# A change to a kernel

A Trainium2 kernel in raw Bass. Each change is traced through the code before it is run; then its result is given, and at the end why.

## The inputs

From the reference program:

~~~python
kernel_name = 'mk_lm_tower_d2_tok_ids512_r4_a0b03f'
~~~

The reference program's inputs, by name, type and shape:

~~~text
x: int32 [4, 512]
itok_BS_0_4999: int32 [4, 512]
fside_BS_numeric_value: float32 [4, 512]
mask_BS_i1_0: int32 [4, 512]
L0_tok_event_table: float32 [5000, 128]
L0_tok_value_table: float32 [1250, 128]
L0_tok_w1: float32 [1, 64]
L0_tok_b1: float32 [64]
L0_tok_w2: float32 [64, 128]
L0_tok_b2: float32 [128]
L0_attn_Wq: float32 [128, 128]
L0_attn_bq: float32 [128]
L0_attn_Wk: float32 [128, 128]
L0_attn_bk: float32 [128]
L0_attn_Wv: float32 [128, 128]
L0_attn_bv: float32 [128]
L0_attn_Wo: float32 [128, 128]
L0_attn_bo: float32 [128]
L0_ffn_Wq: float32 [128, 1024]
L0_ffn_bq: float32 [1024]
L0_ffn_keys: float32 [8, 2, 64, 64]
L0_ffn_w_down: float32 [4096, 128]
L0_ffn_w_up: float32 [4096, 128]
L1_attn_w_q: float32 [128, 512]
L1_attn_w_k: float32 [128, 512]
L1_attn_w_v: float32 [128, 512]
L1_attn_w_out: float32 [512, 128]
L1_attn_b_out: float32 [128]
L1_ffn_gate_weight: float32 [128, 16]
L1_ffn_w1: float32 [16, 128, 128]
L1_ffn_b1: float32 [16, 128]
L1_ffn_w2: float32 [16, 128, 128]
L1_ffn_b2: float32 [16, 128]
~~~

## The kernel

This version passes the check below. Parts that the changes do not touch are left out, as marked.

~~~python
import concourse.bass as bass
from concourse import mybir
from contextlib import ExitStack
def tower(nc, x_idx, val_idx, num_rows, mask_idx, event_table, value_table, tok_w1, tok_b1, tok_w2b2,
          a0_wqkv, a0_bqkv, a0_wo, a0_bo, pk_wqT, pk_bq, pk_keys, pk_down, pk_up,
          a1_wq, a1_wk, a1_wv, a1_wo, a1_bo, moe_gate, moe_w1, moe_b1, moe_w2, moe_b2, out):
    F32, BF16, F32R = mybir.dt.float32, mybir.dt.bfloat16, mybir.dt.float32r
    I32, U32 = mybir.dt.int32, mybir.dt.uint32
    ALU, ACT, AX = mybir.AluOpType, mybir.ActivationFunctionType, mybir.AxisListType
    ds = bass.ds
    P = 128
    B, S, D = 4, 512, 128
    TPB = S // P
    NT = B * TPB
    EPS = 1e-5
    HD = tok_w1.shape[0]
    H = 8
    UNITS = H * TPB
    DH0 = D // H
    AUG = 32
    HPG = P // AUG
    DH1 = 64
    NK, TOP = 64, 8
    HK = H * TOP
    NU, NV = 128, 32
    HALF = P // 2
    GT = 16
    GP = HALF // GT
    IG = 4
    NE, CAP = 16, S // 16 * 2
    EP = 32
    EMB = (0, 4, 5, 6)
    GATED = 9
    with ExitStack() as ctx:
        def sb(name, shape, dt=F32):
            return ctx.enter_context(nc.sbuf_tensor(name, shape, dt))
        def sem(name):
            return ctx.enter_context(nc.semaphore(name))
        bank = [ctx.enter_context(nc.psum_tensor(f"bank{i}", [P, 512], F32))[:, :] for i in range(2)]
        quad = ctx.enter_context(nc.psum_tensor("quad", [P, 4, 512], F32))
        bank += [quad[:, i, :] for i in range(4)]
        bank += [ctx.enter_context(nc.psum_tensor(f"bank{i}", [P, 512], F32))[:, :] for i in (6, 7)]
        h = sb("h", [P, NT * D])
        ident = sb("ident", [P, P])
        ones = sb("ones", [P, P])
        mhalf = sb("mhalf", [P, TPB * H])
        phalf = sb("phalf", [P, TPB * H])
        def h_tile(t):
            return h[:, ds(t * D, D)]
# ... lines 50 to 54 left out
        xnT = sb("xnT", [P, S])
# ... lines 56 to 69 left out
        class Scope:
            def __init__(self):
                self.stack = ExitStack()
            def sb(self, name, shape, dt=F32):
                return self.stack.enter_context(nc.sbuf_tensor(name, shape, dt))
            def close(self):
                self.stack.close()
        class AttentionMemory:
            def __init__(self, n, sc, k_parts):
                self.qT = sc.sb(n + "_qT", [P, H, S], F32R)
                self.kT = sc.sb(n + "_kT", [P, k_parts, H, S], F32R)
                self.v = sc.sb(n + "_v", [P, TPB, H, P], F32R)
                self.eT = sc.sb(n + "_eT", [P, 2, 2, TPB, S], F32R)
                self.e = sc.sb(n + "_e", [P, 3, S])
                self.en = sc.sb(n + "_en", [P, 3, S])
                self.negmax = sc.sb(n + "_negmax", [P, 4])
                self.rowsum = sc.sb(n + "_rowsum", [P, 4])
                self.rrec = sc.sb(n + "_rrec", [P, 4])
# ... lines 88 to 110 left out
        sC = Scope()
        relu_in = sC.sb("relu_in", [P, NV, P])
        vals_t = sC.sb("vals", [P, NV * P])
        vals = vals_t[:].rearrange("p (v t) -> p v t", v=NV)
        one_u_t = sC.sb("one_u", [P, NU, HALF], BF16)
        iota_u_t = sC.sb("iota_u", [P, NU, HALF], BF16)
        one_u, iota_u = one_u_t[:], iota_u_t[:]
        one_v = sC.sb("one_v", [P, NV, HALF], BF16)
        w_v = sC.sb("w_v", [P, 3, NV, HALF], BF16)
        iota8 = sC.sb("iota8", [P, 1, TOP])
        wqT_s = vals_t[:, 0:1024].rearrange("p (h d) -> p h d", h=H)
        keys_s = vals_t[:, 1024:2048].rearrange("p (h n) -> p h n", h=H)
        bqb_s = vals_t[:, 2048:3072].rearrange("p (h t) -> p h t", h=H)
        keyw = sC.sb("keyw", [P, H * P])
        keyb = sC.sb("keyb", [P, H * P])
        sc = sC.sb("sc", [P, H, 2, NK])
        m8 = sC.sb("m8", [P, H, 2, TOP])
        i8 = sC.sb("i8", [P, H, 2, TOP], U32)
        i8f = sC.sb("i8f", [P, H, TOP])
        g_sb = sC.sb("g_sb", [P, 2, GT * NV])
# ... lines 131 to 142 left out
        pT = sC.sb("pT", [P, HALF])
        pres = sC.sb("pres", [P, 2, HALF])
        psp = sC.sb("psp", [P, 3, HALF], BF16)
# ... lines 146 to 172 left out
        consts, v_zero = sem("consts_ready"), sem("v0_cleared")
# ... lines 174 to 179 left out
            def __init__(self, n):
                self.var = sem(n + "_var_ready")
                self.rstd = sem(n + "_rstd_ready")
                self.xn = sem(n + "_xn_ready")
                self.ps = sem(n + "_xnT_in_psum")
                self.sb = sem(n + "_xnT_in_sbuf")
# ... lines 186 to 207 left out
        augT_ps, augT_act, augT_dve = sem("augT_in_psum"), sem("augT_by_act"), sem("augT_by_dve")
        p1_ps, p1_hi, p1_lo = sem("proj1_in_psum"), sem("proj1_hi"), sem("proj1_lo")
        bq_b, kw_ps, kw_sb = sem("bq_spread"), sem("keyw_in_psum"), sem("keyw_in_sbuf")
        sc_ps, sc_raw, sc_sb, best, pexp, uvp_rdy = sem("scores_in_psum"), sem("scores_copied"), sem("scores_ready"), sem("best_ready"), sem("pexp"), sem("uvp_ready")
        uvpT_ps, uvpT_sb, onehot = sem("uvpT_in_psum"), sem("uvpT_in_sbuf"), sem("onehot_ready")
        g_cp, vals_pool = sem("g_copied"), sem("vals_by_pool")
        i8f_rdy = sem("second_index_as_float")
        place_rdy, ext_rdy, psp_rdy, third_w = sem("second_place_one_hot"), sem("second_index_picked"), sem("weight_parts_ready"), sem("third_weight_part")
        g_ps, vals_rdy, in_ps, relu_rdy = sem("g_in_psum"), sem("vals_ready"), sem("inner_in_psum"), sem("relu_ready")
        ffn_ps, ffn_add = sem("ffn_in_psum"), sem("ffn_added")
        lg_ps, lg_sb, lg_exp_in, lg_exp, aff_rdy = sem("gate_in_psum"), sem("gate_max"), sem("gate_exp_in"), sem("gate_exp"), sem("aff_ready")
# ... lines 219 to 224 left out
        def _(sp):
# ... lines 226 to 243 left out
            sp.dma_start(wu_t[:], pk_up).then_inc(ld_exp, 16)
            sp.wait_ge(a0.add, B)
            sp.dma_start(vals_t[:, 0:1024], pk_wqT).then_inc(ld_pk, 16)
            sp.dma_start(vals_t[:, 1024:2048], pk_keys).then_inc(ld_pk, 16)
# ... lines 248 to 261 left out
        def _(pool):
# ... lines 263 to 267 left out
            nc.gpsimd.affine_select(out=ident[:], in_=ident[:], compare_op=ALU.not_equal, fill=1.0, base=0,
                                    pattern=[[-1, P]], channel_multiplier=1).then_inc(consts, 1)
            def gather(b):
                for t in range(b * TPB, (b + 1) * TPB):
                    for rows, idx, table in ((ev_rows, idx_e, event_table), (vv_rows, idx_v, value_table)):
                        nc.gpsimd.indirect_dma_start(
                            out=rows[:, t * D:(t + 1) * D], out_offset=None, in_=table,
                            in_offset=bass.IndirectOffsetOnAxis(ap=idx[:, t:t + 1].bitcast(U32), axis=0)).then_inc(gath[b], 16)
            pool.wait_ge(ld_idx, 32)
            gather(0)
            gather(1)
            def rstd_step(ln, i, n):
                pool.wait_ge(ln.var, i + 1)
                nc.gpsimd.tensor_tensor(rstd[:, 0:n], veps[:, 0:n], mhalf[:, 0:n], ALU.pow).then_inc(ln.rstd, 1)
            def normalise(a, b):
                m = a.mem
                for s in range(UNITS):
                    pool.wait_ge(a.rc, b * UNITS + s + 1)
                    if s >= 3:
                        pool.wait_ge(a.tr, b * UNITS + s - 2)
                    nc.gpsimd.tensor_tensor(m.en[:, s % 3, :], m.e[:, s % 3, :],
                                            m.rrec[:, s % 4:s % 4 + 1].to_broadcast([P, S]),
                                            ALU.mult).then_inc(a.nr, 1)
            def powers0(b):
                rstd_step(lnB, b, TPB)
                if isinstance(b, int) and b == 0:
                    gather(2)
                    gather(3)
                pool.wait_ge(sig2, b + 1)
                nc.gpsimd.tensor_tensor(st0[:, 2], st0[:, 1], phalf[:].rearrange("p (j h) -> p j h", j=TPB),
                                        ALU.pow).then_inc(sigma, 1)
# ... lines 299 to 302 left out
            normalise(a0, B - 1)
            pool.wait_ge(a0.add, B)
            nc.gpsimd.iota(iota_u, [[1, NU], [0, HALF]], base=0, channel_multiplier=0,
                           allow_small_or_imprecise_dtypes=True).then_inc(consts, 1)
            nc.gpsimd.iota(iota8[:], [[0, 1], [1, TOP]], base=0, channel_multiplier=0,
                           allow_small_or_imprecise_dtypes=True).then_inc(consts, 1)
            def scores_bias(t):
                for q in range(2):
                    pool.wait_ge(sc_raw, t * 2 + q + 1)
                    part = sc[:, 4 * q:4 * q + 4].rearrange("p h a n -> p (h a n)")
                    nc.gpsimd.tensor_tensor(part, part, keyb[:, q * 512:(q + 1) * 512], ALU.add).then_inc(sc_sb, 1)
            def pick_second(t):
                pool.wait_ge(i8f_rdy, t + 1)
                pool.wait_ge(place_rdy, t + 1)
                nc.gpsimd.tensor_tensor(ext[:, 1].rearrange("p (h k) a -> p h k a", h=H),
                                        ext[:, 1].rearrange("p (h k) a -> p h k a", h=H),
                                        i8f[:].unsqueeze(2).to_broadcast([P, H, TOP, TOP]),
                                        ALU.mult).then_inc(ext_rdy, 1)
            def third_part(t):
                pool.wait_ge(psp_rdy, t + 1)
                for n in range(2):
                    tok = slice(n * HALF // 2, (n + 1) * HALF // 2)
                    nc.gpsimd.tensor_tensor(w_v[:, 2, :, tok], one_v[:, :, tok],
                                            psp[:, 2, tok].unsqueeze(1).to_broadcast([P, NV, HALF // 2]),
                                            ALU.mult).then_inc(third_w, 1)
            def weigh_second(t):
                for c in range(GP):
                    pool.wait_ge(g_cp, t * GP + c + 1)
                    span = slice(HALF + c * GT, HALF + (c + 1) * GT)
                    nc.gpsimd.tensor_tensor(vals[:, :, span], relu_in[:, :, span],
                                            g_sb[:, c % 2, :].rearrange("p (t v) -> p v t", v=NV),
                                            ALU.mult).then_inc(vals_pool, 1)
            rstd_step(lnC, 0, 1)
            scores_bias(0)
            pick_second(0)
            rstd_step(lnC, 1, 1)
            third_part(0)
            scores_bias(1)
            with pool.Fori(0, NT - 2) as t:
                weigh_second(t)
                pick_second(t + 1)
                rstd_step(lnC, t + 2, 1)
                third_part(t + 1)
                scores_bias(t + 2)
            weigh_second(NT - 2)
            pick_second(NT - 1)
            third_part(NT - 1)
            weigh_second(NT - 1)
            rstd_step(lnD, 0, TPB)
            with pool.Fori(0, B - 1) as b:
# ... lines 353 to 358 left out
        def _(act):
            def copy_xnT(ln, i, n=S, src=None, dst=None):
                act.wait_ge(ln.ps, i + 1)
                nc.scalar.copy(xnT[:, 0:n] if dst is None else dst,
                               bank[7][:, 0:n]).then_inc(ln.sb, 1)
            def attention(a, b, next_ln=None):
                m = a.mem
                def exp(s):
                    act.wait_ge(a.mx, b * UNITS + s + 1)
                    if s >= 3:
                        act.wait_ge(a.nr, b * UNITS + s - 2)
                    nc.scalar.activation(m.e[:, s % 3, :], bank[s % 2][:, :], ACT.Exp,
                                         bias=m.negmax[:, s % 4:s % 4 + 1],
                                         accum_out=m.rowsum[:, s % 4:s % 4 + 1]).then_inc(a.ex, 1)
                def expT_hi(s):
                    hd, j = s // TPB, s % TPB
                    act.wait_ge(a.tr, b * UNITS + s + 1)
                    if j == 0 and hd >= 2:
                        act.wait_ge(a.pv, b * UNITS + TPB * (hd - 1))
                    nc.scalar.copy(m.eT[:, hd % 2, 0, :, j * P:(j + 1) * P],
                                   bank[2 + s % 2].rearrange("p (c n) -> p c n", c=TPB)).then_inc(a.hi, 1)
                def outT(g):
                    act.wait_ge(a.pv, b * UNITS + TPB * a.group * (g + 1))
                    nc.scalar.copy(a.oT[:, g, :], bank[4 + g % 2]).then_inc(a.ots, 1)
                for s in range(UNITS + 9):
                    if s < UNITS:
                        exp(s)
                    if 0 <= s - 3 < UNITS:
                        expT_hi(s - 3)
                    done = s - 8
                    if done > 0 and done % (TPB * a.group) == 0:
                        outT(done // (TPB * a.group) - 1)
                    if s == UNITS + 4 and next_ln is not None:
                        copy_xnT(next_ln, b + 1)
# ... lines 393 to 396 left out
            def heads0(b):
                act.wait_ge(qkv_sb, b * TPB + TPB)
                nc.scalar.square(k2, k4).then_inc(squares, 1)
                nc.scalar.copy(ka[:, :, :, 0:DH0], k4)
                act.wait_ge(dev_rdy, b + 1)
                nc.scalar.square(dev2, dev).then_inc(squares, 1)
                nc.scalar.square(q2, q4).then_inc(squares, 1)
                act.drain()
                act.wait_ge(k_aug_rdy, b + 1)
                nc.scalar.copy(k_st[:, :, :, 0, :].bitcast(F32R), k_aug[:].unsqueeze(2).to_broadcast([P, TPB * H, 2, AUG])).then_inc(st_hi, 1)
                act.wait_ge(v_zero, 1)
                for a in range(HPG):
                    last = nc.scalar.copy(mB.v[:, :, a:H:HPG, a * AUG:a * AUG + DH0],
                                          qkv0[:, :, 2 * D:].rearrange("p j (g a d) -> p j g a d", a=HPG, d=DH0)[:, :, :, a, :])
                last.then_inc(v0_hi, 1)
                for n in range(H):
                    act.wait_ge(augT_ps, b * 2 * H + n + 1)
                    nc.scalar.copy(mB.kT[:, 0, n, :], bank[n % 4][:, :]).then_inc(augT_act, 1)
                    if n == 3:
                        act.wait_ge(nf, b + 1)
                        nc.scalar.activation(st0[:, 6], st0[:, 5], ACT.Exp, scale=-1.0).then_inc(enf, 1)
                act.wait_ge(aug, b + 1)
                nc.scalar.copy(q_st[:, :, 0:2, :].bitcast(F32R), q_aug[:].unsqueeze(2).to_broadcast([P, TPB * H, 2, AUG])).then_inc(st_hi, 1)
                for n in range(0, H, 2):
                    act.wait_ge(augT_ps, b * 2 * H + H + n + 1)
                    nc.scalar.copy(mB.qT[:, n, :], bank[n % 4][:, :]).then_inc(augT_act, 1)
            copy_xnT(lnB, 0)
            heads0(0)
            with act.Fori(0, B - 1) as b:
                attention(a0, b, lnB)
                heads0(b + 1)
            attention(a0, B - 1)
            for n, (dst, src) in enumerate(((keyw, 0), (keyw, 1), (keyb, 2), (keyb, 3))):
                act.wait_ge(kw_ps, n + 1)
                nc.scalar.copy(dst[:, (src % 2) * 512:(src % 2) * 512 + 512], bank[src][:, :]).then_inc(kw_sb, 1)
            def relu_inner(t):
                if not (isinstance(t, int) and t == 0):
                    act.wait_ge(vals_rdy, t * GP)
                    act.wait_ge(vals_pool, t * GP)
                for g in range(NV // IG):
                    act.wait_ge(in_ps, t * (NV // IG) + g + 1)
                    nc.scalar.activation(relu_in[:, IG * g:IG * g + IG, :],
                                         bank[g % 2][:, :].rearrange("p (v t) -> p v t", v=IG),
                                         ACT.Relu).then_inc(relu_rdy, 1)
            def softmax_exp(t):
                act.wait_ge(best, t + 1)
                nc.scalar.activation(pe_[:], pe_[:], ACT.Exp).then_inc(pexp, 1)
            def copy_xnT_tile(t):
                if not (isinstance(t, int) and t == 0):
                    act.wait_ge(in_ps, t * (NV // IG))
                copy_xnT(lnC, t, P)
            def copy_uvpT(t):
                act.wait_ge(uvpT_ps, t + 1)
                for dst, c in ((uT, 1), (vT, 2), (pT, 3)):
                    for q in range(2):
                        last = nc.scalar.copy(dst[q * HALF:(q + 1) * HALF, :],
                                              bank[7][q * HALF:(q + 1) * HALF,
                                                      c * P + q * HALF:c * P + (q + 1) * HALF])
                last.then_inc(uvpT_sb, 1)
            def copy_scores(t):
                if not (isinstance(t, int) and t == 0):
                    act.wait_ge(best, t)
                for q in range(2):
                    act.wait_ge(sc_ps, t * 2 + q + 1)
                    nc.scalar.copy(sc[:, 4 * q:4 * q + 4].rearrange("p h a n -> p (h a n)"),
                                   bank[q][:, :]).then_inc(sc_raw, 1)
            def second_index(t):
                act.wait_ge(best, t + 1)
                if not (isinstance(t, int) and t == 0):
                    act.wait_ge(ext_rdy, t)
                nc.scalar.copy(i8f[:], i8[:, :, 1, :]).then_inc(i8f_rdy, 1)
            def copy_weights(t):
                for c in range(GP):
                    act.wait_ge(g_ps, t * GP + c + 1)
                    if c >= 2:
                        act.wait_ge(vals_pool, t * GP + c - 1)
                    nc.scalar.copy(g_sb[:, c % 2, :], quad[:, 2 * (c % 2) + 1, :]).then_inc(g_cp, 1)
            copy_xnT_tile(0)
            copy_scores(0)
            relu_inner(0)
# ... lines 477 to 495 left out
            def heads1(b):
                for n in range(2 * H + TPB):
                    act.wait_ge(p1_ps, b * (2 * H + TPB) + n + 1)
                    src = bank[n % 4][:, :]
                    if n < H:
                        nc.scalar.mul(mD.qT[:, n, :], src, a1.scale).then_inc(p1_hi, 1)
                    elif n < 2 * H:
                        nc.scalar.copy(mD.kT[:, 0, n - H, :], src).then_inc(p1_hi, 1)
                    else:
                        nc.scalar.copy(mD.v[:, n - 2 * H, :, 0:DH1],
                                       src.rearrange("p (h d) -> p h d", h=H)).then_inc(p1_hi, 1)
            copy_xnT(lnD, 0)
            heads1(0)
# ... lines 509 to 512 left out
            for b in range(B):
                act.wait_ge(lnE.ps, b + 1)
                nc.scalar.copy(xnT[:], bank[7][:, :])
                nc.scalar.copy(xnT_all[:, b * S:(b + 1) * S], bank[7][:, :]).then_inc(lnE.sb, 1)
            act.wait_ge(lg_exp_in, 1)
            nc.scalar.activation(logit, logit, ACT.Exp).then_inc(lg_exp, 1)
            def gelu(b, e):
                act.wait_ge(hid_ps, b * NE + e + 1)
                if isinstance(b, int) and b == 0 and e < 2:
                    pass
                else:
                    act.wait_ge(y_ps, b * NE + e - 1)
                nc.scalar.activation(hidT[:, e % 2, :], bank[e % 2][:, :], ACT.Gelu_apprx_tanh,
                                     bias=b1e[:, e:e + 1]).then_inc(hid_sb, 1)
            def keep_y0(e):
                act.wait_ge(y_ps, e + 1)
                nc.scalar.copy(y0[:, e, :], bank[2 + e % 2]).then_inc(y0_sb, 1)
            gelu(0, 0)
            act.wait_ge(affT_ps, 1)
# ... lines 532 to 543 left out
        def _(dve):
            V = nc.vector
            def ln_stats(ln, first, n):
                for j in range(n):
                    V.bn_stats(stats[:, j, :], h_tile(first + j))
                dve.drain()
                for j in range(n):
                    V.bn_aggr(mv[:, j, :], stats[:, j, :])
                dve.drain()
                V.tensor_scalar(veps[:, 0:n], mv[:, 0:n, 1], EPS, None, ALU.add).then_inc(ln.var, 1)
            def ln_scale(ln, i, first, n):
                if ln is lnE and i:
                    dve.wait_ge(ln.ps, i)
                dve.wait_ge(ln.rstd, i + 1)
                for j in range(n):
                    last = V.tensor_scalar(xn[:, j, :], h_tile(first + j), mv[:, j, 0:1], rstd[:, j:j + 1],
                                           ALU.subtract, ALU.mult)
                last.then_inc(ln.xn, 1)
            def layer_norm(ln, i, first, n):
                ln_stats(ln, first, n)
                ln_scale(ln, i, first, n)
            def attention(a, b, next_ln=None):
                m = a.mem
                def rowmax(s):
                    dve.wait_ge(a.qk, b * UNITS + s + 1)
                    V.tensor_reduce(m.negmax[:, s % 4:s % 4 + 1], bank[s % 2][:, :], AX.X, ALU.max,
                                    negate=True).then_inc(a.mx, 1)
                def invert(s):
                    dve.wait_ge(a.ex, b * UNITS + s + 1)
                    if s >= 4:
                        dve.wait_ge(a.nr, b * UNITS + s - 3)
                    V.reciprocal(m.rrec[:, s % 4:s % 4 + 1], m.rowsum[:, s % 4:s % 4 + 1]).then_inc(a.rc, 1)
                def expT_lo(s):
                    hd, j = s // TPB, s % TPB
                    dve.wait_ge(a.hi, b * UNITS + s + 1)
                    part = m.eT[:, hd % 2, :, :, j * P:(j + 1) * P]
                    V.tensor_tensor(part[:, 1], bank[2 + s % 2].rearrange("p (c n) -> p c n", c=TPB),
                                    part[:, 0].bitcast(F32), ALU.subtract).then_inc(a.lo, 1)
                for s in range(UNITS + 4):
                    if s < UNITS:
                        rowmax(s)
                    if 0 <= s - 1 < UNITS:
                        invert(s - 1)
                    if 0 <= s - 4 < UNITS:
                        expT_lo(s - 4)
                    if s == UNITS and next_ln is not None:
                        ln_stats(next_ln, (b + 1) * TPB, TPB)
                    if s == UNITS + 2 and next_ln is not None:
                        ln_scale(next_ln, b + 1, (b + 1) * TPB, TPB)
            def residual(a, b):
                dve.wait_ge(a.proj, b + 1)
                V.tensor_tensor(h[:, ds(b * S, S)], h[:, ds(b * S, S)], bank[6], ALU.add).then_inc(a.add, 1)
# ... lines 596 to 604 left out
            def embed(b):
                span = slice(b * S, (b + 1) * S)
                dve.wait_ge(emb_ps, b + 1)
                V.tensor_tensor(h[:, span].rearrange("p (j d) -> p j d", j=TPB),
                                bank[EMB[b]][:, :].rearrange("p (j d) -> p j d", j=TPB),
                                mask_f[:, b * TPB:(b + 1) * TPB].unsqueeze(2).to_broadcast([P, TPB, D]), ALU.mult)
                dve.wait_ge(gath[b], 16 * 2 * TPB)
                V.tensor_tensor(ev_rows[:, span], ev_rows[:, span], vv_rows[:, span], ALU.add)
                dve.drain()
                V.tensor_tensor(h[:, span], h[:, span], ev_rows[:, span], ALU.add).then_inc(h_ready, 1)
                dve.drain()
            def heads0(b, before=None):
                def wide(s):
                    return st0[:, s].unsqueeze(3).to_broadcast([P, TPB, H, DH0])
# ... lines 619 to 687 left out
            dve.wait_ge(ld_pk, 48)
            V.tensor_copy(bqb_s, bq_s[:].unsqueeze(2).to_broadcast([P, H, P])).then_inc(bq_b, 1)
            def half_max():
                for n in range(2 * H):
                    V.max(m8[:, n // 2, n % 2, :], sc[:, n // 2, n % 2, :])
                dve.drain()
            def half_index(q):
                for n in range(q * H, q * H + H):
                    V.max_index(i8[:, n // 2, n % 2, :], m8[:, n // 2, n % 2, :], sc[:, n // 2, n % 2, :])
            def pair_scores():
                V.tensor_tensor(pair_s[:], m8[:, :, 0, :].unsqueeze(3).to_broadcast([P, H, TOP, TOP]),
                                m8[:, :, 1, :].unsqueeze(2).to_broadcast([P, H, TOP, TOP]), ALU.add)
            def pair_best():
                for n in range(H):
                    V.max(b8[:, n, :], pair_s[:, n].rearrange("p a b -> p (a b)"))
                dve.drain()
                V.tensor_tensor(pe_[:], b8[:], b8[:, :, 0:1].to_broadcast([P, H, TOP]),
                                ALU.subtract).then_inc(best, 1)
                for n in range(H):
                    V.max_index(bi[:, n, :], b8[:, n, :], pair_s[:, n].rearrange("p a b -> p (a b)"))
                dve.drain()
            def expert_numbers(t):
                flat = bi[:].rearrange("p h k -> p (h k)")
                V.tensor_scalar(bab[:, 1], flat, TOP - 1, None, ALU.bitwise_and)
                V.tensor_scalar(bab[:, 0], flat, 3, None, ALU.logical_shift_right)
                dve.wait_ge(pexp, t + 1)
                V.tensor_reduce(pz[:, 0], pe_[:], AX.X, ALU.add)
                dve.drain()
                for s in (1, 0):
                    last = V.tensor_tensor(ext[:, s], bab[:, s].unsqueeze(2).to_broadcast([P, HK, TOP]),
                                           iota8[:].to_broadcast([P, HK, TOP]), ALU.is_equal)
                    if s:
                        last.then_inc(place_rdy, 1)
                V.reciprocal(pz[:, 1], pz[:, 0])
                dve.drain()
# ... lines 723 to 729 left out
                V.tensor_reduce(ij[:, 0], ext[:, 0], AX.X, ALU.add)
                dve.wait_ge(ext_rdy, t + 1)
                V.tensor_reduce(ij[:, 1], ext[:, 1], AX.X, ALU.add)
                dve.drain()
# ... lines 734 to 738 left out
                V.scalar_tensor_tensor(uvp[:, 1], jhi[:].unsqueeze(1).to_broadcast(both), -float(NV),
                                       ij[:, 1:2].to_broadcast(both), ALU.mult, ALU.add).then_inc(uvp_rdy, 1)
            def one_hots(t, meanwhile=None):
                dve.wait_ge(uvpT_sb, t + 1)
                V.tensor_copy(psp[:, 0], pT[:])
                V.tensor_tensor(one_v[:], iota_u[:, 0:NV, :], vT[:].unsqueeze(1).to_broadcast([P, NV, HALF]),
                                ALU.is_equal)
                dve.drain()
                V.tensor_tensor(pres[:, 0], pT[:], psp[:, 0], ALU.subtract)
                V.tensor_tensor(w_v[:, 0], one_v[:], psp[:, 0].unsqueeze(1).to_broadcast([P, NV, HALF]), ALU.mult)
                if meanwhile is not None:
                    meanwhile()
                dve.drain()
                V.tensor_copy(psp[:, 1], pres[:, 0])
                dve.drain()
                V.tensor_tensor(psp[:, 2], pres[:, 0], psp[:, 1], ALU.subtract).then_inc(psp_rdy, 1)
                V.tensor_tensor(w_v[:, 1], one_v[:], psp[:, 1].unsqueeze(1).to_broadcast([P, NV, HALF]), ALU.mult)
                for c in range(GP):
                    tok = slice(c * GT, (c + 1) * GT)
                    V.tensor_tensor(one_u[:, :, tok], iota_u[:, :, tok],
                                    uT[:, tok].unsqueeze(1).to_broadcast([P, NU, GT]),
                                    ALU.is_equal).then_inc(onehot, 1)
            def weigh(t, c):
                dve.wait_ge(g_ps, t * GP + c + 1)
                if c == 0:
                    dve.wait_ge(relu_rdy, (t + 1) * (NV // IG))
                span = slice(c * GT, (c + 1) * GT)
                V.tensor_tensor(vals[:, :, span], relu_in[:, :, span],
                                quad[:, 2 * (c % 2), :].rearrange("p (t v) -> p v t", v=NV),
                                ALU.mult).then_inc(vals_rdy, 1)
            def ffn_residual(t):
                dve.wait_ge(ffn_ps, t + 1)
                V.tensor_tensor(h_tile(t), h_tile(t), bank[6][:, 0:D], ALU.add).then_inc(ffn_add, 1)
            dve.wait_ge(kw_sb, 4)
            dve.wait_ge(consts, 3)
            layer_norm(lnC, 0, 0, 1)
            dve.wait_ge(sc_sb, 2)
            ln_stats(lnC, 1, 1)
            half_max()
# ... lines 778 to 784 left out
            def spread_and_best(t):
                dve.wait_ge(sc_sb, 2 * (t + 2))
                weigh(t, 0)
                half_max()
# ... lines 789 to 809 left out
            def heads1(b, before=None):
                for n in range(2 * H + TPB):
# ... lines 812 to 815 left out
                    if n < H:
                        half = mD.qT[DH1:P, n, :]
                        V.scalar_tensor_tensor(half, src[DH1:P, :], a1.scale, half.bitcast(F32),
                                               ALU.mult, ALU.subtract).then_inc(p1_lo, 1)
                    elif n < 2 * H:
                        V.tensor_tensor(mD.kT[:, 1, n - H, :], src, mD.kT[:, 0, n - H, :].bitcast(F32),
                                        ALU.subtract).then_inc(p1_lo, 1)
                    else:
                        part = mD.v[:, n - 2 * H, :, :]
                        V.tensor_tensor(part[:, :, DH1:P], src.rearrange("p (h d) -> p h d", h=H),
                                        part[:, :, 0:DH1].bitcast(F32), ALU.subtract).then_inc(p1_lo, 1)
            layer_norm(lnD, 0, 0, TPB)
            heads1(0)
# ... lines 829 to 868 left out
            def add_y0(e):
                for j in range(TPB):
                    last = V.scalar_tensor_tensor(h[:, j * D:(j + 1) * D], y0[:, e, j * D:(j + 1) * D],
                                                  gN[:, j * P + e:j * P + e + 1], h[:, j * D:(j + 1) * D],
                                                  ALU.mult, ALU.add)
                return last
# ... lines 875 to 897 left out
        def _(pe):
            mm, tp = nc.tensor.matmul, nc.tensor.transpose
            def transpose_xn(ln, i, n=TPB):
                pe.wait_ge(ln.xn, i + 1)
                for j in range(n):
                    last = tp(bank[7][:, j * P:(j + 1) * P], xn[:, j, :], ident[:])
                last.then_inc(ln.ps, 1)
            def attention(a, b, logits, next_ln=None):
                m = a.mem
                def expT(s):
                    pe.wait_ge(a.nr, b * UNITS + s + 1)
                    if s >= 2:
                        pe.wait_ge(a.lo, b * UNITS + s - 1)
                    for c in range(TPB):
                        last = tp(bank[2 + s % 2][:, c * P:(c + 1) * P], m.en[:, s % 3, c * P:(c + 1) * P], ident[:])
                    last.then_inc(a.tr, 1)
                def pv(s):
                    hd, c = s // TPB, s % TPB
                    g = hd // a.group
                    if c == 0:
                        pe.wait_ge(a.lo, b * UNITS + TPB * (hd + 1))
                    if s % (TPB * a.group) == 0 and g >= 2:
                        pe.wait_ge(a.ots, b * a.groups + g - 1)
                    for part in range(2):
                        last = mm(bank[4 + g % 2], m.v[:, c, hd, :], m.eT[:, hd % 2, part, c, :],
                                  start=(hd % a.group == 0 and c == 0 and part == 0),
                                  stop=(hd % a.group == a.group - 1 and c == TPB - 1 and part == 1))
                    last.then_inc(a.pv, 1)
                for s in range(UNITS + 8):
                    if s < UNITS:
                        if s >= 2:
                            pe.wait_ge(a.ex, b * UNITS + s - 1)
                        logits(s)
                    if 0 <= s - 3 < UNITS:
                        expT(s - 3)
                    if s >= 8:
                        pv(s - 8)
                    if s == UNITS + 3 and next_ln is not None:
                        transpose_xn(next_ln, b + 1)
            def project(a, b, wo, bo):
                pe.wait_ge(a.ots, b * a.groups + a.groups)
                for j in range(TPB):
                    dst = bank[6][:, j * D:(j + 1) * D]
                    for g in range(a.groups):
                        mm(dst, a.oT[:, g, j * P:(j + 1) * P], wo(g), start=(g == 0), stop=False)
                    last = mm(dst, ones[0:1, :], bo, start=False, stop=True)
                last.then_inc(a.proj, 1)
            pe.wait_ge(ld_tok, 80)
            pe.wait_ge(tanh_done, B + 1)
            for b in range(B):
# ... lines 948 to 950 left out
                last.then_inc(emb_ps, 1)
            pe.wait_ge(consts, 1)
            pe.wait_ge(ld_a0, 64)
            def logits0(s):
                hd, j = s // TPB, s % TPB
                mm(bank[s % 2][:, :], mB.qT[:, hd, j * P:(j + 1) * P], mB.kT[:, 0, hd, :],
                   start=True, stop=True).then_inc(a0.qk, 1)
            def project0(b):
                project(a0, b, lambda g: wo0[:, g, :], bo0[:])
            def heads0(b, before=None):
                pe.wait_ge(lnB.sb, b + 1)
                for j in range(TPB):
                    mm(bank[j][:, 0:3 * D], xnT[:, j * P:(j + 1) * P], wqkv0[:], start=True, stop=True).then_inc(qkv_ps, 1)
                if before is not None:
                    project0(before)
                pe.wait_ge(qkv_sb, b * TPB + TPB)
                for n in range(2 * H):
                    if n % H == 0:
                        pe.wait_ge(st_lo, 2 * b + n // H + 1)
                    if n >= 4:
                        if n - 4 < H or n % 2 == 0:
                            pe.wait_ge(augT_act, b * 12 + (n - 3 if n - 4 < H else H + (n - 4 - H) // 2 + 1))
                        else:
                            pe.wait_ge(augT_dve, b * 4 + (n - 4 - H) // 2 + 1)
                    for j in range(TPB):
                        row = j * H + n % H
                        src = q_st[:, row, :, :].rearrange("p q a -> p (q a)") if n >= H else \
                            k_st[:, row, :, :, :].rearrange("p q r a -> p (q r a)")
                        last = tp(bank[n % 4][:, j * P:(j + 1) * P], src, ident[:])
                    last.then_inc(augT_ps, 1)
                pe.wait_ge(v0_lo, b + 1)
                pe.wait_ge(augT_act, b * 12 + 12)
                pe.wait_ge(augT_dve, b * 4 + 4)
# ... lines 984 to 992 left out
            for k, lhs in enumerate((wqT_s, bqb_s)):
                for q in range(2):
                    for n in range(H // 2):
                        hd = q * (H // 2) + n
                        last = mm(bank[2 * k + q][:, n * P:(n + 1) * P], lhs[:, hd, :], keys_s[:, hd, :],
                                  start=True, stop=True)
                    last.then_inc(kw_ps, 1)
            pe.wait_ge(kw_sb, 4)
            pe.wait_ge(ld_exp, 32)
            def scores(t):
                pe.wait_ge(lnC.sb, t + 1)
                if not (isinstance(t, int) and t == 0):
                    pe.wait_ge(relu_rdy, t * (NV // IG))
                for q in range(2):
                    mm(bank[q][:, :], xnT[:, 0:P], keyw[:, q * 512:(q + 1) * 512],
                       start=True, stop=True).then_inc(sc_ps, 1)
            def transpose_uvp(t):
                pe.wait_ge(uvp_rdy, t + 1)
                for n in range(3):
                    last = tp(bank[7][:, (n + 1) * P:(n + 2) * P], uvp[:, n].rearrange("p q k -> p (q k)"), ident[:])
                last.then_inc(uvpT_ps, 1)
            def inner(t):
                for g in range(NV // IG):
                    if g < 2:
                        pe.wait_ge(sc_raw, t * 2 + g + 1)
                    else:
                        pe.wait_ge(relu_rdy, t * (NV // IG) + g - 1)
                    for q in range(IG):
                        last = mm(bank[g % 2][:, q * P:(q + 1) * P], wd[:, IG * g + q, :], xnT[:, 0:P],
                                  start=True, stop=True)
                    last.then_inc(in_ps, 1)
            def spread(t):
                for c in range(GP):
                    pe.wait_ge(onehot, t * GP + c + 1)
                    if c % 2 == 0:
                        pe.wait_ge(third_w, 2 * t + c // 2 + 1)
                    if c >= 2:
                        pe.wait_ge(vals_rdy, t * GP + c - 1)
                        pe.wait_ge(g_cp, t * GP + c - 1)
                    for i in range(GT):
                        for q in range(2):
                            rows = slice(q * HALF, (q + 1) * HALF)
                            tok = c * GT + i
                            for s in range(3):
                                last = mm(quad[:, 2 * (c % 2) + q, i * NV:(i + 1) * NV], one_u[rows, :, tok],
                                          w_v[rows, s, :, tok], start=(s == 0), stop=(s == 2))
                    last.then_inc(g_ps, 1)
            def combine(t, between=None):
                pe.wait_ge(vals_rdy, (t + 1) * GP)
                pe.wait_ge(vals_pool, (t + 1) * GP)
                for v in range(NV):
                    if v == 3 * NV // 4 and between is not None:
                        between()
                    last = mm(bank[6][:, 0:D], vals[:, v, :], wu[:, v, :], start=(v == 0), stop=(v == NV - 1))
                last.then_inc(ffn_ps, 1)
            def next_scores(t):
                pe.wait_ge(uvpT_sb, t)
                transpose_xn(lnC, t, 1)
                scores(t)
# ... lines 1052 to 1067 left out
            def logits1(s):
                hd, j = s // TPB, s % TPB
                for part in range(2):
                    last = mm(bank[s % 2][:, :], mD.qT[:, hd, j * P:(j + 1) * P], mD.kT[:, part, hd, :],
                              start=(part == 0), stop=(part == 1))
                last.then_inc(a1.qk, 1)
            def project1(b):
                pe.wait_ge(ld_wo1, 16)
                project(a1, b, lambda g: wo1[:, g, :], bo1[:])
# ... lines 1077 to 1108 left out
            def up(b, e):
                if not (isinstance(b, int) and b == 0 and e < 2):
                    pe.wait_ge(hid_sb, b * NE + e - 1)
                mm(bank[e % 2][:, :], w1e[:, e, :], xnT_all[:, ds(b * S, S)], start=True, stop=True).then_inc(hid_ps, 1)
            def down(b, e):
                pe.wait_ge(hid_sb, b * NE + e + 1)
                for j in range(TPB):
                    last = mm(bank[2 + e % 2][:, j * D:(j + 1) * D], hidT[:, e % 2, j * P:(j + 1) * P], w2e[:, e, :],
                              start=True, stop=True)
                last.then_inc(y_ps, 1)
            def b2_term(b):
                if b >= 2:
                    pe.wait_ge(y_add, b - 1)
                for j in range(TPB):
                    last = mm(bank[4 + b % 2][:, j * D:(j + 1) * D], gT[b * EP:(b + 1) * EP, j * P:(j + 1) * P],
                              b2e[b * EP:(b + 1) * EP, :], start=True, stop=True)
                last.then_inc(b2_ps, 1)
# ... lines 1126 to 1151 left out
_OUT = ((4, 512, 128), "float32")
def kernel(**inputs):
# ... lines 1154 to 1157 left out
    P, H, NK = 128, 8, 64
    c = np.ascontiguousarray
    def twice(w):
        return c(np.broadcast_to(w.reshape(P, 8, 1, 64), (P, 8, 2, 64))).reshape(P, 1024)
# ... lines 1162 to 1200 left out
    aps = {k: nc.dram_tensor("in_" + k, a.shape, mybir.dt.from_np(a.dtype), kind="ExternalInput").ap()
           for k, a in arrays.items()}
    out = nc.dram_tensor("out_0", _OUT[0], mybir.dt.float32, kind="ExternalOutput").ap()
# ... lines 1204 to 1207 left out
~~~

## The check

Each version is built for the chip and then run in the instruction-level simulator with its race detector on. The run must end, and the outputs must be finite and agree with the reference within bounds. A version can fail by a data race, a semaphore race, a deadlock, NaN or inf, wrong values, a read of memory that it has not written, or a refusal by the build. The simulator fills memory that was never written with NaN and refuses most reads of bytes that still belong to an earlier tile.

## Change 1, to the kernel above

~~~diff
--- before.py
+++ after.py
@@ -40,6 +40,8 @@
         quad = ctx.enter_context(nc.psum_tensor("quad", [P, 4, 512], F32))
         bank += [quad[:, i, :] for i in range(4)]
         bank += [ctx.enter_context(nc.psum_tensor(f"bank{i}", [P, 512], F32))[:, :] for i in (6, 7)]
+        def spread_out(c, q):
+            return quad[:, 2 * (c % 2):2 * (c % 2) + 2, :].rearrange("p k (t q v) -> p (k t) q v", q=2, v=NV)[:, :, q, :]
         h = sb("h", [P, NT * D])
         ident = sb("ident", [P, P])
         ones = sb("ones", [P, P])
@@ -116,13 +118,14 @@
         iota_u_t = sC.sb("iota_u", [P, NU, HALF], BF16)
         one_u, iota_u = one_u_t[:], iota_u_t[:]
         one_v = sC.sb("one_v", [P, NV, HALF], BF16)
-        w_v = sC.sb("w_v", [P, 3, NV, HALF], BF16)
+        w_v = sC.sb("w_v", [P, 3, 2, NV, HALF], BF16)
         iota8 = sC.sb("iota8", [P, 1, TOP])
         wqT_s = vals_t[:, 0:1024].rearrange("p (h d) -> p h d", h=H)
         keys_s = vals_t[:, 1024:2048].rearrange("p (h n) -> p h n", h=H)
         bqb_s = vals_t[:, 2048:3072].rearrange("p (h t) -> p h t", h=H)
         keyw = sC.sb("keyw", [P, H * P])
-        keyb = sC.sb("keyb", [P, H * P])
+        keyb = sC.sb("keyb", [1, 2, H * P], F32R)
+        ones_r = sC.sb("ones_r", [1, P], F32R)
         sc = sC.sb("sc", [P, H, 2, NK])
         m8 = sC.sb("m8", [P, H, 2, TOP])
         i8 = sC.sb("i8", [P, H, 2, TOP], U32)
@@ -208,11 +211,12 @@
         augT_ps, augT_act, augT_dve = sem("augT_in_psum"), sem("augT_by_act"), sem("augT_by_dve")
         p1_ps, p1_hi, p1_lo = sem("proj1_in_psum"), sem("proj1_hi"), sem("proj1_lo")
         bq_b, kw_ps, kw_sb = sem("bq_spread"), sem("keyw_in_psum"), sem("keyw_in_sbuf")
-        sc_ps, sc_raw, sc_sb, best, pexp, uvp_rdy = sem("scores_in_psum"), sem("scores_copied"), sem("scores_ready"), sem("best_ready"), sem("pexp"), sem("uvp_ready")
+        sc_ps, sc_sb, best, pexp, uvp_rdy = sem("scores_in_psum"), sem("scores_in_sbuf"), sem("best_ready"), sem("pexp"), sem("uvp_ready")
         uvpT_ps, uvpT_sb, onehot = sem("uvpT_in_psum"), sem("uvpT_in_sbuf"), sem("onehot_ready")
         g_cp, vals_pool = sem("g_copied"), sem("vals_by_pool")
+        kb_lo = sem("keyb_lo")
         i8f_rdy = sem("second_index_as_float")
-        place_rdy, ext_rdy, psp_rdy, third_w = sem("second_place_one_hot"), sem("second_index_picked"), sem("weight_parts_ready"), sem("third_weight_part")
+        place_rdy, ext_rdy, psp_rdy, w_second = sem("second_place_one_hot"), sem("second_index_picked"), sem("weight_parts_ready"), sem("second_half_weights")
         g_ps, vals_rdy, in_ps, relu_rdy = sem("g_in_psum"), sem("vals_ready"), sem("inner_in_psum"), sem("relu_ready")
         ffn_ps, ffn_add = sem("ffn_in_psum"), sem("ffn_added")
         lg_ps, lg_sb, lg_exp_in, lg_exp, aff_rdy = sem("gate_in_psum"), sem("gate_max"), sem("gate_exp_in"), sem("gate_exp"), sem("aff_ready")
@@ -306,11 +310,8 @@
                            allow_small_or_imprecise_dtypes=True).then_inc(consts, 1)
             nc.gpsimd.iota(iota8[:], [[0, 1], [1, TOP]], base=0, channel_multiplier=0,
                            allow_small_or_imprecise_dtypes=True).then_inc(consts, 1)
-            def scores_bias(t):
-                for q in range(2):
-                    pool.wait_ge(sc_raw, t * 2 + q + 1)
-                    part = sc[:, 4 * q:4 * q + 4].rearrange("p h a n -> p (h a n)")
-                    nc.gpsimd.tensor_tensor(part, part, keyb[:, q * 512:(q + 1) * 512], ALU.add).then_inc(sc_sb, 1)
+            nc.gpsimd.memset(w_v[:], 0.0)
+            nc.gpsimd.memset(ones_r[:].bitcast(F32), 1.0).then_inc(consts, 1)
             def pick_second(t):
                 pool.wait_ge(i8f_rdy, t + 1)
                 pool.wait_ge(place_rdy, t + 1)
@@ -318,13 +319,17 @@
                                         ext[:, 1].rearrange("p (h k) a -> p h k a", h=H),
                                         i8f[:].unsqueeze(2).to_broadcast([P, H, TOP, TOP]),
                                         ALU.mult).then_inc(ext_rdy, 1)
-            def third_part(t):
+            def weights_second(t):
+                pool.drain()
                 pool.wait_ge(psp_rdy, t + 1)
                 for n in range(2):
                     tok = slice(n * HALF // 2, (n + 1) * HALF // 2)
-                    nc.gpsimd.tensor_tensor(w_v[:, 2, :, tok], one_v[:, :, tok],
-                                            psp[:, 2, tok].unsqueeze(1).to_broadcast([P, NV, HALF // 2]),
-                                            ALU.mult).then_inc(third_w, 1)
+                    for k in range(3):
+                        last = nc.gpsimd.tensor_tensor(w_v[HALF:P, k, 1, :, tok], one_v[HALF:P, :, tok],
+                                                       psp[HALF:P, k, tok].unsqueeze(1).to_broadcast([HALF, NV, HALF // 2]),
+                                                       ALU.mult)
+                    last.then_inc(w_second, 1)
+                pool.drain()
             def weigh_second(t):
                 for c in range(GP):
                     pool.wait_ge(g_cp, t * GP + c + 1)
@@ -333,20 +338,17 @@
                                             g_sb[:, c % 2, :].rearrange("p (t v) -> p v t", v=NV),
                                             ALU.mult).then_inc(vals_pool, 1)
             rstd_step(lnC, 0, 1)
-            scores_bias(0)
             pick_second(0)
             rstd_step(lnC, 1, 1)
-            third_part(0)
-            scores_bias(1)
+            weights_second(0)
             with pool.Fori(0, NT - 2) as t:
                 weigh_second(t)
                 pick_second(t + 1)
                 rstd_step(lnC, t + 2, 1)
-                third_part(t + 1)
-                scores_bias(t + 2)
+                weights_second(t + 1)
             weigh_second(NT - 2)
             pick_second(NT - 1)
-            third_part(NT - 1)
+            weights_second(NT - 1)
             weigh_second(NT - 1)
             rstd_step(lnD, 0, TPB)
             with pool.Fori(0, B - 1) as b:
@@ -426,9 +428,12 @@
                 attention(a0, b, lnB)
                 heads0(b + 1)
             attention(a0, B - 1)
-            for n, (dst, src) in enumerate(((keyw, 0), (keyw, 1), (keyb, 2), (keyb, 3))):
+            for n in range(2):
                 act.wait_ge(kw_ps, n + 1)
-                nc.scalar.copy(dst[:, (src % 2) * 512:(src % 2) * 512 + 512], bank[src][:, :]).then_inc(kw_sb, 1)
+                nc.scalar.copy(keyw[:, n * 512:(n + 1) * 512], bank[n][:, :]).then_inc(kw_sb, 1)
+            for n in range(2):
+                act.wait_ge(kw_ps, n + 3)
+                nc.scalar.copy(keyb[:, 0, n * 512:(n + 1) * 512], bank[2 + n][0:1, :]).then_inc(kw_sb, 1)
             def relu_inner(t):
                 if not (isinstance(t, int) and t == 0):
                     act.wait_ge(vals_rdy, t * GP)
@@ -459,7 +464,7 @@
                 for q in range(2):
                     act.wait_ge(sc_ps, t * 2 + q + 1)
                     nc.scalar.copy(sc[:, 4 * q:4 * q + 4].rearrange("p h a n -> p (h a n)"),
-                                   bank[q][:, :]).then_inc(sc_raw, 1)
+                                   bank[q][:, :]).then_inc(sc_sb, 1)
             def second_index(t):
                 act.wait_ge(best, t + 1)
                 if not (isinstance(t, int) and t == 0):
@@ -470,7 +475,7 @@
                     act.wait_ge(g_ps, t * GP + c + 1)
                     if c >= 2:
                         act.wait_ge(vals_pool, t * GP + c - 1)
-                    nc.scalar.copy(g_sb[:, c % 2, :], quad[:, 2 * (c % 2) + 1, :]).then_inc(g_cp, 1)
+                    nc.scalar.copy(g_sb[:, c % 2, :].rearrange("p (t v) -> p t v", v=NV), spread_out(c, 1)).then_inc(g_cp, 1)
             copy_xnT_tile(0)
             copy_scores(0)
             relu_inner(0)
@@ -741,18 +746,20 @@
             def one_hots(t, meanwhile=None):
                 dve.wait_ge(uvpT_sb, t + 1)
                 V.tensor_copy(psp[:, 0], pT[:])
+                dve.drain()
+                V.tensor_tensor(pres[:, 0], pT[:], psp[:, 0], ALU.subtract)
+                dve.drain()
+                V.tensor_copy(psp[:, 1], pres[:, 0])
+                dve.drain()
+                V.tensor_tensor(psp[:, 2], pres[:, 0], psp[:, 1], ALU.subtract)
                 V.tensor_tensor(one_v[:], iota_u[:, 0:NV, :], vT[:].unsqueeze(1).to_broadcast([P, NV, HALF]),
-                                ALU.is_equal)
-                dve.drain()
-                V.tensor_tensor(pres[:, 0], pT[:], psp[:, 0], ALU.subtract)
-                V.tensor_tensor(w_v[:, 0], one_v[:], psp[:, 0].unsqueeze(1).to_broadcast([P, NV, HALF]), ALU.mult)
+                                ALU.is_equal).then_inc(psp_rdy, 1)
                 if meanwhile is not None:
                     meanwhile()
                 dve.drain()
-                V.tensor_copy(psp[:, 1], pres[:, 0])
-                dve.drain()
-                V.tensor_tensor(psp[:, 2], pres[:, 0], psp[:, 1], ALU.subtract).then_inc(psp_rdy, 1)
-                V.tensor_tensor(w_v[:, 1], one_v[:], psp[:, 1].unsqueeze(1).to_broadcast([P, NV, HALF]), ALU.mult)
+                for k in range(3):
+                    V.tensor_tensor(w_v[0:HALF, k, 0], one_v[0:HALF],
+                                    psp[0:HALF, k].unsqueeze(1).to_broadcast([HALF, NV, HALF]), ALU.mult)
                 for c in range(GP):
                     tok = slice(c * GT, (c + 1) * GT)
                     V.tensor_tensor(one_u[:, :, tok], iota_u[:, :, tok],
@@ -764,13 +771,16 @@
                     dve.wait_ge(relu_rdy, (t + 1) * (NV // IG))
                 span = slice(c * GT, (c + 1) * GT)
                 V.tensor_tensor(vals[:, :, span], relu_in[:, :, span],
-                                quad[:, 2 * (c % 2), :].rearrange("p (t v) -> p v t", v=NV),
+                                spread_out(c, 0).rearrange("p t v -> p v t"),
                                 ALU.mult).then_inc(vals_rdy, 1)
             def ffn_residual(t):
                 dve.wait_ge(ffn_ps, t + 1)
                 V.tensor_tensor(h_tile(t), h_tile(t), bank[6][:, 0:D], ALU.add).then_inc(ffn_add, 1)
-            dve.wait_ge(kw_sb, 4)
-            dve.wait_ge(consts, 3)
+            for n in range(2):
+                dve.wait_ge(kw_sb, n + 3)
+                part = keyb[:, :, n * 512:(n + 1) * 512]
+                V.tensor_tensor(part[:, 1], bank[2 + n][0:1, :], part[:, 0].bitcast(F32), ALU.subtract).then_inc(kb_lo, 1)
+            dve.wait_ge(consts, 4)
             layer_norm(lnC, 0, 0, 1)
             dve.wait_ge(sc_sb, 2)
             ln_stats(lnC, 1, 1)
@@ -998,14 +1008,18 @@
                                   start=True, stop=True)
                     last.then_inc(kw_ps, 1)
             pe.wait_ge(kw_sb, 4)
+            pe.wait_ge(kb_lo, 2)
+            pe.wait_ge(consts, 4)
             pe.wait_ge(ld_exp, 32)
             def scores(t):
                 pe.wait_ge(lnC.sb, t + 1)
                 if not (isinstance(t, int) and t == 0):
                     pe.wait_ge(relu_rdy, t * (NV // IG))
                 for q in range(2):
-                    mm(bank[q][:, :], xnT[:, 0:P], keyw[:, q * 512:(q + 1) * 512],
-                       start=True, stop=True).then_inc(sc_ps, 1)
+                    span = slice(q * 512, (q + 1) * 512)
+                    mm(bank[q][:, :], xnT[:, 0:P], keyw[:, span], start=True, stop=False)
+                    mm(bank[q][:, :], ones_r[:], keyb[:, 0, span], start=False, stop=False)
+                    mm(bank[q][:, :], ones_r[:], keyb[:, 1, span], start=False, stop=True).then_inc(sc_ps, 1)
             def transpose_uvp(t):
                 pe.wait_ge(uvp_rdy, t + 1)
                 for n in range(3):
@@ -1014,7 +1028,7 @@
             def inner(t):
                 for g in range(NV // IG):
                     if g < 2:
-                        pe.wait_ge(sc_raw, t * 2 + g + 1)
+                        pe.wait_ge(sc_sb, t * 2 + g + 1)
                     else:
                         pe.wait_ge(relu_rdy, t * (NV // IG) + g - 1)
                     for q in range(IG):
@@ -1025,17 +1039,17 @@
                 for c in range(GP):
                     pe.wait_ge(onehot, t * GP + c + 1)
                     if c % 2 == 0:
-                        pe.wait_ge(third_w, 2 * t + c // 2 + 1)
+                        pe.wait_ge(w_second, 2 * t + c // 2 + 1)
                     if c >= 2:
                         pe.wait_ge(vals_rdy, t * GP + c - 1)
                         pe.wait_ge(g_cp, t * GP + c - 1)
                     for i in range(GT):
-                        for q in range(2):
-                            rows = slice(q * HALF, (q + 1) * HALF)
-                            tok = c * GT + i
-                            for s in range(3):
-                                last = mm(quad[:, 2 * (c % 2) + q, i * NV:(i + 1) * NV], one_u[rows, :, tok],
-                                          w_v[rows, s, :, tok], start=(s == 0), stop=(s == 2))
+                        half_pair = GT // 2
+                        out_cols = slice(i % half_pair * 2 * NV, (i % half_pair + 1) * 2 * NV)
+                        for k in range(3):
+                            last = mm(quad[:, 2 * (c % 2) + i // half_pair, out_cols], one_u[:, :, c * GT + i],
+                                      w_v[:, k, :, :, c * GT + i].rearrange("p q v -> p (q v)"),
+                                      start=(k == 0), stop=(k == 2))
                     last.then_inc(g_ps, 1)
             def combine(t, between=None):
                 pe.wait_ge(vals_rdy, (t + 1) * GP)
~~~

### Trace

**Step 1. The hunks in order.**
1. `spread_out(c, q)`: a view of `quad` banks `2*(c%2)` and `2*(c%2)+1`.
2. `w_v` becomes `[P, 3, 2, NV, HALF]` bf16, `keyb` becomes `[1, 2, 1024]` F32R, `ones_r` `[1, P]` F32R is new.
3. Semaphores: `sc_raw` goes, `kb_lo` is new, `third_w` becomes `w_second`.
4. Pool: `scores_bias` goes; memsets of `w_v` and `ones_r`, the second raising `consts`.
5. Pool: `weights_second` writes `w_v[HALF:P, k, 1]`, with a drain at each end.
6. Pool call list updated.
7. ScalarE: `keyw` from banks 0 and 1, `keyb[:, 0]` from row 0 of banks 2 and 3.
8. `copy_scores` raises `sc_sb`.
9. `copy_weights` reads `spread_out(c, 1)`.
10. `one_hots` reordered; writes `w_v[0:HALF, k, 0]`.
11. `weigh` reads `spread_out(c, 0)`; VectorE writes `keyb[:, 1]`; `consts` wait becomes 4.
12. TensorE: two new waits; the bias is added by two `ones_r` matmuls.
13. `inner` waits on `sc_sb`.
14. `spread`: three matmuls per token pair over all 128 rows, 64 columns each.

**Step 2. Space.** `w_v` grows from 3·32·64·2 = 12288 to 24576 bytes per partition. `keyb` grows from 4096 to 8192 bytes, `ones_r` adds 512. Growth is 16896 bytes. Some of the other allocations of scope `sC` are left out, so the total cannot be formed.

**Step 3. Layout of `spread`.** Token i of chunk c goes to bank `2*(c%2) + i//8`, columns `(i%8)*64` to `+64`, ordered q then v. For c=0, i=0: bank 0, 0:64. For c=1, i=9: bank 3, 64:128. For c=3, i=15: bank 3, 448:512. The view splits 512 as t=8, q=2, v=32, and `(k t)` has steps 512 and 64, which merge into 16 tokens. Reader and writer agree. Rows `0:HALF` are nonzero only in block q=0 and rows `HALF:P` only in block q=1, provided the other two blocks hold zero. The moving operand `(q v)` has steps 2048 and 64 with 32 counts, so it merges to one step of 64.

Do the groups disturb each other's written-bits? The three matmuls of a group are consecutive, and each group ends before the next `start=True` in that bank, so only finished sums lose their bits.

**Step 4. Two readers on one bank.** Before the change, for chunk c, VectorE read `quad[:, 2 * (c % 2), :]` and ScalarE read `quad[:, 2 * (c % 2) + 1, :]`: separate banks. Now `weigh` reads `spread_out(c, 0)` and `copy_weights` reads `spread_out(c, 1)`. For c=0 both cover `quad` banks 0 and 1, on all 128 partitions: VectorE columns 0:32, 64:96 and on, ScalarE columns 32:64, 96:128 and on.

Is one read ordered after the other? The waits for t=0:
- `weigh(0, 0)`: `g_ps >= 1`, `relu_rdy >= 8`.
- `copy_weights`, c=0: `g_ps >= 1`.
- c=1: both wait `g_ps >= 2` only.
- c=2: `weigh` waits `g_ps >= 3`; the copy waits `g_ps >= 3` and `vals_pool >= 1`.
- t=15, c=3: `weigh` waits `g_ps >= 64`; the copy waits `g_ps >= 64`, `vals_pool >= 62`.

`weigh` has no wait on `g_cp`, and `copy_weights` has no wait on `vals_rdy`. `vals_pool >= 1` follows `g_cp >= 1`, that is, ScalarE's own earlier copy, and says nothing of `weigh`. Both reads are released by the same `g_ps` increment. The Trainium skill, "PSUM — Partial Sum Buffer", states that two engines on the same bank and quadrant at once raise a collision error, a ScalarE read against a VectorE read included, and at disjoint columns too, and that colliding readers get wrong data. `spread_and_best` and the ScalarE call list are partly left out. The printed lines show an unordered pair of accesses to one bank on every chunk, first at t=0, c=0: a bank conflict.

**Step 5. The `keyb` split.** ScalarE raises `kw_sb` to 3 on its read of bank 2 and to 4 on bank 3. VectorE waits `kw_sb >= n + 3` before it reads `bank[2 + n][0:1, :]`, so each bank has one reader at a time; while VectorE is on bank 2, ScalarE is on bank 3. The subtraction has one PSUM input. TensorE waits `kw_sb >= 4` and `kb_lo >= 2` before it reads `keyb` or rewrites those banks. `bqb_s` is broadcast along its columns, so every row of the product is equal and row 0 suffices. The removed `dve.wait_ge(kw_sb, 4)` is replaced by the n=1 wait for 4.

**Step 6. `consts`.** Increments: `affine_select` 1, two iotas 2 and 3, the `ones_r` memset 4. Waits for 4 need all four, whatever their order; the wait for 1 comes long before the others, which sit behind `a0.add >= B`.

The memset of `w_v` carries no increment. Does `consts >= 4` cover it? The Trainium skill, "GPSIMD Engine Reference", says an instruction completes when all eight cores are done with it, and each core starts the next instruction after its share of the one before. That supports the order per core, though it warns that consecutive Pool instructions are no barrier. A second path exists: `weights_second(0)` begins with `pool.drain()`, which covers Pool's own writes and, through `w_second`, TensorE's reads. VectorE's write to `w_v[0:HALF, k, 0]` follows `ext_rdy >= 1`, raised by a later Pool instruction over all partitions. This stays a small risk.

**Step 7. `ones_r`.** It is written through `.bitcast(F32)` and read by the matmul as F32R, in one group with an F32 matmul. Both operands of each bias matmul are F32R on partition 0. Whether the build demands an F32R writer, the Trainium skill does not say; this is an open risk of refusal.

**Step 8. `sc_sb`.** Two increments per tile as before. `inner(0)` waits 1 and 2, `inner(15)` 31 and 32; VectorE waits 2, then `2*(t+2)`. ScalarE is now the producer, and its copy both frees the bank and fills `sc`. The counts hold. Pool's removed waits on `sc_raw` guarded only the removed add.

**Step 9. `one_hots` and `weights_second`.** Each dependent step of `psp` has a drain before it. `psp_rdy` sits on the `one_v` write, directly after the `psp[:, 2]` write on the same in-order queue; the passing code needed a drain for `one_v` and had one, so the coverage of `psp[:, 2]` now rests on VectorE finishing in order, a lesser risk. `w_second` reaches `2t+1` for tokens 0:32 and `2t+2` for 32:64, matching c=0 and c=2. Its increment is on k=2; each core handles the same partitions for all k. Rewrite of `psp` and `one_v` for t+1 follows `uvpT_sb`, `uvp_rdy`, `ext_rdy >= t+2`, which Pool raises after the closing drain of `weights_second(t)`. That drain orders it.

**Step 10. Weighing.** A refusal by the build (space, or the `ones_r` writer) would come first, but neither follows from the printed lines. The `w_v` memset without an increment and `psp[:, 2]` are possible only. The shared banks of step 4 lack an ordering on every schedule, from the first `spread`. The forecast is a PSUM bank conflict between `weigh` and `copy_weights`, reported as a data race.

Verdict before the run: it fails with a data race (chance of passing: 17 in 100).

### Result

The version failed with a data race.

~~~text
PsumBankConflict: PSUM bank conflict (core 0): DVE READ(quad) and the earlier Activation READ(quad) both use PSUM bank 2, partitions 0-31, and nothing orders them: the earlier instruction is Activation instruction #391 and engine DVE is only synchronized with Activation instructions through #390.
Prior Instruction I-1432 : ACT TensorCopy wait:S[g_in_psum]>=R[Activation_tmp_1429] out=[dt.float32@g_sb_set:[[1024, 128], [1, 512]]] in=[dt.float32@quad_set+32:[[2048, 128], [64, 16], [1, 32]]]  update:S[g_copied]++1
Current Instruction I-3227 : DVE TensorTensor wait:S[relu_ready]>=R[DVE_tmp_3224] out=[dt.float32@vals_set:[[4096, 128], [128, 32], [1, 16]]] in=[dt.float32@relu_in_set:[[4096, 128], [128, 32], [1, 16]], dt.float32@quad_set:[[2048, 128], [1, 32], [64, 16]]] op=AluOpType.mult  update:S[vals_ready]++1
~~~

## Trying a fix

Step 4 found this fault. The DVE read is `weigh`, with `relu_ready` marking c=0; Activation #391 is `copy_weights`; bank 2 is `quad` bank 0. DVE is synchronized only through #390. `weigh` needs a `g_cp` wait for its own chunk, keeping the merged matmuls.

~~~diff
--- before.py
+++ after.py
@@ -768,4 +768,5 @@
             def weigh(t, c):
                 dve.wait_ge(g_ps, t * GP + c + 1)
+                dve.wait_ge(g_cp, t * GP + c + 1)
                 if c == 0:
                     dve.wait_ge(relu_rdy, (t + 1) * (NV // IG))
~~~

For each chunk the VectorE read now follows the ScalarE copy of the same banks. The new risk is a cycle, but the message shows the c=0 copy running ahead of `weigh`, and copies c=2 and 3 need only `weigh` of c-2 through `g_ps`. Later `g_cp` increments follow the counted ones on one engine. The left-out call lists and a hidden later fault remain, both of small weight. Chance of passing: 88 in 100.

The patched version passed the check.

The run confirms that `weigh` behind `g_cp` passes the check, without a deadlock; the patched version was not run on a chip. The wait cures the fault and keeps the merged matmuls, but gives up the overlap of the two reads of one chunk. The forecast's "need only `weigh` of c-2" is too narrow: those copies also wait for `vals_pool`. A `vals_rdy` wait in `copy_weights` is another place, untried.

## Why change 1 failed

The rule that decides the case comes from the Trainium skill, "PSUM — Partial Sum Buffer": two engines may not use one bank and quadrant at once. Before the change the same waits sufficed, because each reader had a bank of its own. A chip would be harmed when the reads overlap: a collision error and mostly wrong data (not run).

The trace in hindsight. Step 4 decided it, and it holds: the pair, the banks and the waits are right. That t is 0 is likely, not printed.

The result settles the build doubts of steps 2 and 7: space and the `ones_r` writer were accepted. The lesser risks of steps 6 and 9, the `w_v` memset without an increment and `psp_rdy` on the `one_v` write, stand unchanged in the patched version; the simulator accepted them, and the chip is not run.

Steps 4, 6 and 9 rested partly on left-out lines, among them parts of the call lists and of `expert_numbers`; step 2 lacked part of the allocations.

To carry over. When a change relays a matmul output across PSUM banks, list the banks that each reader's view spans. Accesses by two different engines need separate banks or quadrants, or something that orders one after the other; two readers released by the same semaphore increment are not ordered by it, and interleaved columns do not keep them apart.
